# A change to a kernel

A Trainium2 kernel in raw Bass. Each change is traced through the code before it is run; then its result is given, and at the end why.

## The inputs

From the reference program:

~~~python
kernel_name = 'mk_gnn_preln_d2_gnn_r8_27dfb2'
~~~

The reference program's inputs, by name, type and shape:

~~~text
x: float32 [6250, 512]
src: int32 [100000]
dst: int32 [100000]
L0_gnn_W_src: float32 [512, 512]
L0_gnn_b_src: float32 [512]
L0_gnn_W_dst: float32 [512, 512]
L0_gnn_b_dst: float32 [512]
L0_gnn_W_val: float32 [512, 512]
L0_gnn_b_val: float32 [512]
L0_gnn_attn_l: float32 [8, 64]
L0_gnn_attn_r: float32 [8, 64]
L1_gnn_W1: float32 [512, 512]
L1_gnn_b1: float32 [512]
L1_gnn_W2: float32 [512, 512]
L1_gnn_b2: float32 [512]
~~~

## The kernel

This version passes the check below. Parts that the changes do not touch are left out, as marked.

~~~python
import numpy as np
import concourse.bass as bass
from concourse import mybir
from contextlib import ExitStack
F32 = mybir.dt.float32
BF16 = mybir.dt.bfloat16
F16 = mybir.dt.float16
I32 = mybir.dt.int32
ALU = mybir.AluOpType
ACT = mybir.ActivationFunctionType
AX = mybir.AxisListType
ds = bass.ds
P = 128
N, E, D, H = 6250, 100000, 512, 8
F = D // H
KC = D // P
TILES = -(-N // P)
NP = TILES * P
LAST = N - (TILES - 1) * P
J = -(-E // P)
EP = J * P
SLOTS = 8
BANKS = 4
AW = D + H
class Cut:
    def __init__(self, chunks):
        self.chunks = chunks
        self.edges = chunks * P
        self.groups = EP // self.edges
        self.slots = SLOTS // chunks
        unroll = 2 * self.slots
        self.steps = -(-(self.groups + TILES - 1) // unroll) * unroll
        self.blocks = -(-self.steps // P)
CUT = Cut(2)
CHUNK_BLOCKS = -(-J // P)
UNITS = J // 2
RING = (6, 8)
SIXTH = -(-2 ** 16 // 6)
GE = CUT.edges
GROUPS = CUT.groups
SP = CUT.steps
XL = 8
OS = 8
EARLY_X1 = 20
LATE_X1 = 16
IDX = 24
PER_IDX = IDX // 2
GPAD = -(-J // IDX) * IDX
LAG = 2
OFFS = 8
WORD = 1023
MSGS = 3
PAIRS = 3
WB = 12
ROW = 391
ROWS = EP // ROW
SEEK = 7
HALF = 24
XACT = 3
AHEAD = 8
GCOLS = 250
PCOLS = J - GCOLS
PB = -(-PCOLS // P)
Q = 4
ZW = 184
KT = 4
NA = -(-TILES // KT)
EARLY = 16
V1 = 9
V_AT = (V1 + 18, V1 + 25)
EXP_AT = (V1 + 31, V1 + 32)
W_AT = (V1 + 36, V1 + 37, V1 + 37, V1 + 38, V1 + 39, V1 + 39, TILES, TILES)
HT = 4
ER_LOAD = 104
RDEN = 8
XR = 4
SHORT = 3
BIG = 1e38
EPS = 1e-5
SLOPE = 0.2
class Step:
    def __init__(self, k, j, count, inner, turn=None):
        self.k, self.j, self.count, self.inner, self.turn = k, j, count, inner, turn
    def live(self, lag=0):
        return self.inner or 0 <= self.k - lag < self.count
    def past(self, n, lag=0):
        return self.inner or self.k - lag >= n
def pipelined(eng, count, unroll, lag, body, tail=0):
    lo = -(-(lag + unroll) // unroll) * unroll
    hi = lo + (count - tail - lo) // unroll * unroll
    for k in range(lo):
        body(Step(k, k % unroll, count, False, k // unroll))
    if hi > lo:
        with eng.Fori(0, (hi - lo) // unroll) as i:
            for j in range(unroll):
                body(Step(i * unroll + (lo + j), j, count, True, i + lo // unroll))
    for k in range(max(lo, hi), count + lag):
        body(Step(k, k % unroll, count, False, k // unroll))
def build(nc, x, src, dst, W_src, b_src, W_dst, b_dst, W_val, b_val, attn_l, attn_r, W1, b1, W2, b2, out):
    ctx = ExitStack()
    with ctx:
        def sb(name, shape, dt=F32):
            return ctx.enter_context(nc.sbuf_tensor(name, shape, dt))
        def ps(name, shape):
            return ctx.enter_context(nc.psum_tensor(name, shape, F32))
        def sem(name):
            return ctx.enter_context(nc.semaphore(name))
        def dram(name, shape, dt=F32):
            return nc.dram_tensor(name, shape, dt, kind="Internal").ap()
# ... lines 110 to 124 left out
        big = sb("big", [P, TILES * AW])
        edge = sb("edge", [P, 2 * J * H])
        rows_wmat = sb("rows_wmat", [P, SLOTS * AW + KC * (D + 2 * H)])
        rows_w = rows_wmat[:, 0:SLOTS * AW].rearrange("p (s n) -> p s n", n=AW)
        wmat = rows_wmat[:, SLOTS * AW:].rearrange("p (k n) -> p k n", k=KC)
        gat_ring = rows_wmat[:, 0:2 * RING[0] * AW].rearrange("p (s n) -> p s n", n=AW)[:, :, 0:D]
        bias = sb("bias", [P, D])
        ident = sb("ident", [P, P])
        ones = sb("ones", [P, P])
        shift = sb("shift", [P, P])
        last_hot = sb("last_hot", [1, P])
        iota = sb("iota", [P, P])
        node_i = sb("node_i", [P, TILES], I32)
        low_i4 = sb("low_i4", [P, KT], I32)
        low_id = sb("low_id", [P, KT])
        far_id = sb("far_id", [P, 1])
        step_i = sb("step_i", [P, CUT.blocks], I32)
        stepf = sb("stepf", [P, CUT.blocks])
        gidx = sb("gidx", [P, CUT.blocks], I32)
        tile0 = sb("tile0", [P, CUT.blocks])
        pad_i = sb("pad_i", [1, 2, EP - E], I32)
        blr = sb("blr", [P, 2 * H])
        x1_stats = sb("x1_stats", [P, 2, 6])
        mv = sb("mv", [P, 2, 2])
        std = sb("std", [P, 2])
        rstd = sb("rstd", [P, 2])
        nmr = sb("nmr", [P, 2])
        epsc = sb("epsc", [P, 1])
        twoc = sb("twoc", [P, 1])
        eler_hots = sb("eler_hots", [P, TILES * 2 * H])
        src_flat = sb("src_flat", [P, SP + SP // 2 + SP], I32)
        need_i = sb("need_i", [P, CUT.blocks], I32)
        slotcol_i = [sb(f"slotcol_i_{name}", [P, CUT.blocks], I32) for name in ("gat", "gcn")]
        ends_row = sb("ends_row", [1, UNITS + 1], I32)
        src_group = sb("src_group", [P, GPAD], I32)
        ndrel = sb("ndrel", [P, 2 * SP])
        slot_i = sb("slot_i", [1, 8 + CUT.blocks * P], I32)
        hist = sb("hist", [P, TILES])
        dinv = sb("dinv", [P, TILES])
        ind = sb("ind", [P, TILES])
        small = sb("small", [P, 8, TILES])
        er_idx = sb("er_idx", [P, TILES], I32)
        zeros = sb("zeros", [P, ZW])[:, :]
        row_idx = sb("row_idx", [P, 2, IDX], I32)
        need_row = src_flat[0:1, 0:SP // 2]
        slot_row = [src_flat[0:1, SP // 2 + n * SP:SP // 2 + (n + 1) * SP] for n in range(2)]
        edgecols_i = sb("edgecols_i", [P, 2], I32)
        edgecols = sb("edgecols", [P, 2])
        stepcols = sb("stepcols", [P, 6, CUT.blocks])
        tail_st = sb("tail_st", [P, 2, H])
        carry = sb("carry", [P, H])
        el = edge[:, 0:J * H].rearrange("p (j h) -> p j h", h=H)
        top = edge[:, J * H:2 * J * H].rearrange("p (j h) -> p j h", h=H)
        w_step = edge[:, 0:SP * 2 * H].rearrange("p (w q) -> p w q", q=2 * H)
        w_rows = edge[:, SP * 2 * H:SP * 2 * H + 2 * GE * H].rearrange("p (b n) -> p b n", b=2)
        msgs = edge[:, SP * 2 * H:SP * 2 * H + MSGS * 2 * AW].rearrange("p (m c n) -> p m c n", m=MSGS, n=AW)
        gcn_ring = edge[:, 0:2 * RING[1] * D].rearrange("p (s n) -> p s n", n=D)
        xr_ring = edge[:, 0:XR * D].rearrange("p (s n) -> p s n", n=D)
        early_x1 = edge[:, 2 * RING[1] * D:2 * RING[1] * D + 8 * D].rearrange("p (s n) -> p s n", n=D)
        rden = edge[:, SP * 2 * H + 2 * GE * H:SP * 2 * H + 2 * GE * H + TILES * H].rearrange("p (t h) -> p t h", h=H)
        eler = eler_hots[:, :].rearrange("p (t q) -> p t q", q=2 * H)
        onehot = eler_hots[:, 0:4 * P].rearrange("p (b c n) -> p b c n", b=2, c=2)
        dist = eler_hots[:, 4 * P:6 * P].rearrange("p (c n) -> p c n", c=2)
        stat = big[:, TILES * D:TILES * (D + 6)].rearrange("p (t s) -> p t s", s=6)
        ln = small[:, 0:4, :]
        iota_i = small[:, 4:7, :].rearrange("p s t -> p (s t)")[:, 0:P].bitcast(I32)
        W_src_sb = wmat[:, :, 0:D]
        rows = rows_w[:, :, 0:D]
        setup = edge[:, J * H + J:J * H + J + (KC + 4) * D].rearrange("p (s n) -> p s n", n=D)
        W_dst_sb = setup[:, 0:KC, :]
        attn_sb = setup[:, KC:KC + 2, :]
        bsd_sb = setup[:, KC + 2:KC + 4, :]
        seek_ring = edge[:, J * H + J:J * H + J + 2 * SEEK * ROW].bitcast(I32).rearrange("p (s n) -> p s n", n=ROW)
        lasts_i = ends_row[:, 0:ROWS - 1]
        lasts = slot_i[0:1, 0:ROWS - 1].bitcast(F32)
        node, row_of, in_row = small[:, 4, :], small[:, 5, :], small[:, 7, :]
        elerT = rows_w[0:2 * H, 6:8, 0:D]
        b2_row = rows[:, 0, :]
        deg, eps_deg = small[:, 2, :], small[:, 3, :]
        def late_slot(k):
            return 2 * ((UNITS - RING[1] + k % LATE_X1 // 2) % RING[1]) + k % 2
        def x1_early(t):
            return early_x1[:, t, :] if t < 8 else rows[:, t - 8, :] if t < 16 else wmat[:, t - 16, 0:D]
        class Region:
            def __init__(self, ap):
                self.ap, self.at = ap, 0
            def __call__(self, n):
                self.at += n
                assert self.at <= self.ap.shape[1]
                return self.ap[:, self.at - n:self.at]
        part = Region(edge[:, :])
        fold = part(KC * D).rearrange("p (k n) -> p k n", k=KC)
        bfold = part(2 * D).rearrange("p (s n) -> p s n", s=2)
        g_i = [src_group[0:1, 0:GROUPS], src_group[0:1, GROUPS:2 * GROUPS]]
        part = Region(edge[:, 0:PCOLS * H])
        g_row = part(2 * CUT.blocks * P)[0:1, :].rearrange("p (s g) -> p s g", s=2)
        below = part(SEEK * (ROW // 2 + 1)).bitcast(BF16).rearrange("p (s n) -> p s n", s=SEEK)
        g_first = stepcols[:, 2, :]
        g_val = stepcols[:, 3, :].bitcast(BF16).rearrange("p (g v) -> p g v", v=2)
        part = Region(edge[:, J * H:2 * J * H])
        dst_i = part(J).bitcast(I32)
        blk_i = part(J).bitcast(I32)
# ... lines 227 to 254 left out
        def low_blocks():
            whole, rest = divmod(PCOLS, P)
            blocks = [((misc, hist_ps)[lo // BANKS], lo, min(BANKS, whole - lo), P) for lo in range(0, whole, BANKS)]
            return blocks + [(sum_ps[0], whole, 1, rest)] * (rest > 0)
        def ht_out(slot):
            return rows[:, (4, 5, 0, 1)[slot], :]
        def acc(t):
            return big[:, ds(t * AW, D)]
        def first(t):
            return big[:, ds(t * D, D)]
# ... lines 265 to 268 left out
        misc = ps("misc", [P, D])
        sum_ps, half_ps = mm + tr, sm + [hist_ps, misc]
        w_ps = [bank[:, 0:WB * 2 * H].rearrange("p (w q) -> p w q", q=2 * H) for bank in (sum_ps[3], half_ps[3])]
        ends_kept, tabs_kept, tabs_in, chunks_in = map(sem, ("ends_kept", "tabs_kept", "tabs_in", "chunks_in"))
        pad_set, const_set, ident_set, edges_kept, fold_in, edges_in, dst_in = map(sem, (
# ... lines 274 to 305 left out
        for n, (name, c) in enumerate((("gat", 0), ("gcn1", 1), ("gcn2", 1))):
            units = RING[c]
            agg.append(dict(
                weighted=c == 0, units=units, freed=1 + c,
                rows_in=(gat_rows_in, gcn_rows_in)[c], idx_before=[16 * n * batches[b] for b in range(2)],
                rows_before=[32 * (n == 2) * len(range(u, UNITS, units)) for u in range(units)],
# ... lines 312 to 314 left out
        xb_set, w_ps_set, msg_set = sem("xb_set"), sem("w_ps_set"), sem("msg_set")
# ... lines 316 to 330 left out
        def slot_total(t, par, per=16):
            return (t - par) * (per // 2) + per
        def all_landed(eng, pair, count):
            for b in range(2):
                n = sum(1 for k in range(count) if k // AHEAD % 2 == b)
                if n:
                    eng.wait_ge(pair[b], 16 * n)
        def all_kept(eng, pair, per=16):
            eng.wait_ge(pair[0], per * ((TILES + 1) // 2))
            eng.wait_ge(pair[1], per * (TILES // 2))
        def all_placed(eng):
            eng.wait_ge(w_placed, 2 * CUT.blocks)
            eng.wait_ge(w_placed_odd, 2 * CUT.blocks)
        waits_passed = {eng: sem(f"waits_passed_{eng}") for eng in ("pool", "dve")}
        def wait_alone(name, eng, which, value):
            eng.wait_ge(which, value)
            eng.sem_inc(waits_passed[name], 1)
        def on_all(vec):
            return vec.rearrange("(a n) -> a n", a=1).broadcast_to([P, D])
# ... lines 350 to 353 left out
        def _(dve):
            def did(ins):
                prep[0] += 1
                ins.then_inc(dve_prep, 1)
                dve.wait_ge(dve_prep, prep[0])
            def issue(ins):
                prep[0] += 1
                ins.then_inc(dve_prep, 1)
            def settle():
                dve.wait_ge(dve_prep, prep[0])
            def turned():
                pe_steps[0] += 1
                dve.wait_ge(pe_prep, pe_steps[0])
# ... lines 367 to 375 left out
            def statistics(chunks):
                for c in chunks:
                    dve.wait_ge(x_in[c], 16)
                    with dve.Fori(0, 2) as i:
                        for n in range(XL // 2):
                            t = i * (XL // 2) + (c * XL + n)
                            dve.bn_stats(stat[:, t, :], first(t)).then_inc(stat_set, 1)
# ... lines 383 to 415 left out
            def find_rows(g):
                at = slice(g * SEEK, (g + 1) * SEEK)
                if rows_counted[0]:
                    dve.wait_ge(counted, rows_counted[0])
                for t in range(at.start, at.stop):
                    issue(dve.tensor_scalar(below[:, t % SEEK, 0:ROWS - 1], hist_ps[:, 0:ROWS - 1], node[:, t:t + 1], None,
                                            ALU.is_lt, ALU.add, accum_out=row_of[:, t:t + 1]))
                settle()
                did(dve.tensor_copy(er_idx[:, at], row_of[:, at]))
                marks[f"rows{g}"] = prep[0]
            def count_in_rows(g):
                dve.wait_ge(seek_in[g % 2], 16 * SEEK * (g // 2 + 1))
                if rows_counted[0]:
                    dve.wait_ge(counted, rows_counted[0])
                rows_counted[0] += SEEK
                for t in range(g * SEEK, (g + 1) * SEEK):
                    dve.tensor_scalar(below[:, t % SEEK, 0:ROW], seek_ring[:, t % (2 * SEEK), :], node[:, t:t + 1], None,
                                      ALU.is_lt, ALU.add, accum_out=in_row[:, t:t + 1]).then_inc(counted, 1)
# ... lines 434 to 476 left out
            def split(at, to):
                as_is = lambda ap: ap[:, 0:whole * KT, :].rearrange("p (a k) h -> p a k h", k=KT)
                parts = el_parts[:, at, :, :, :]
                return ((parts[:, :, :, 0:whole].rearrange("p k h a -> p a k h"), as_is(to)),
                        (parts[:, 0, :, whole], to[:, whole * KT, :]))
# ... lines 482 to 621 left out
            def scores(at):
                did(dve.tensor_tensor(el[:, at, :], el[:, at, :], top[:, at, :], ALU.add))
                did(dve.scalar_tensor_tensor(el[:, at, :], el[:, at, :], SLOPE, el[:, at, :], ALU.mult, ALU.max))
# ... lines 625 to 664 left out
            def top_local(h):
                issue(dve.tensor_tensor_scan(top[:, late, h], pen[:, late], el[:, late, h], top[:, PCOLS - 1, h:h + 1],
                                             ALU.add, ALU.max))
            carries(top_local, False)
            marks["top"] = prep[0]
            def back_local(h):
                issue(dve.tensor_tensor_scan(top[:, ::-1, h], pen[:, 1:J + 1][:, ::-1], top[:, ::-1, h], -BIG,
                                             ALU.add, ALU.max))
# ... lines 673 to 691 left out
            def load_offs(k):
                return nc.values_load_multi_w_load_instructions(
                    slot_i[0:1, ds(k, OFFS)], engines=(mybir.EngineType.DVE,), min_val=0,
                    max_val=(TILES - 1) * AW, skip_runtime_bounds_check_because="clamped when the table is made")[1]
            def aggregate_weighted(a):
                offs, need, slot = [None], [None], [None]
                def step(s):
# ... lines 699 to 708 left out
                    if s.live():
                        weights = w_ps[s.j // WB][:, s.j % WB, :].rearrange("p (c h) -> p c h", c=2)
                        if s.j % WB == 0:
                            dve.wait_ge(w_ps_set, s.turn * 2 + (s.j // WB + 1))
                        if s.j % 2 == 0:
                            dve.wait_ge(a["rows_ready"], need[0][s.j % OFFS // 2] & WORD)
# ... lines 715 to 718 left out
                    if s.live(LAG):
                        w, bank = s.k - LAG, (s.j - LAG) % PAIRS
                        dve.wait_ge(a["step_sum"], w + 1)
                        if s.past(1, LAG):
                            dve.wait_ge(a["acc_added"], 2 * w)
                        o = offs[0][s.j % OFFS]
                        for half, bank_ps in enumerate((sum_ps[bank], half_ps[bank])):
                            part = big[:, ds(o + half * (AW // 2), AW // 2)]
                            dve.tensor_tensor(part, part, bank_ps[:, 0:AW // 2], ALU.add).then_inc(a["acc_added"], 1)
                pipelined(dve, SP, 2 * WB, LAG, step)
            def aggregate(a):
                offs = [None]
                def step(s):
                    if s.j % OFFS == 0:
                        offs[0] = load_offs(s.k)
                    if s.live(LAG):
                        w, bank = s.k - LAG, (s.j - LAG) % BANKS
                        dve.wait_ge(a["step_sum"], w + 1)
                        if s.past(1, LAG):
                            dve.wait_ge(a["acc_added"], w)
                        o = offs[0][s.j % OFFS]
                        dve.tensor_tensor(big[:, ds(o, D)], big[:, ds(o, D)], sum_ps[bank][:, :], ALU.add).then_inc(a["acc_added"], 1)
                pipelined(dve, SP, OFFS, LAG, step)
            dve.wait_ge(tabs_in, 64)
            dve.wait_ge(big_zeroed, 1)
            aggregate_weighted(agg[0])
            def bank_out(m, s, lag):
                if s.live(lag):
                    t, par = s.k - lag, (s.j - lag) % 2
                    dve.wait_ge(m["turned"], t + 1)
                    if s.past(2, lag):
                        dve.wait_ge(m["summed"], t - 1)
                    dve.tensor_copy(rows[:, 4 + par, :], tr[par][:, :]).then_inc(m["hT_set"], 1)
            dve.wait_ge(bval_in, 16)
            dve.wait_ge(agg[0]["acc_added"], 2 * SP)
            den = big[:, :].rearrange("p (t n) -> p t n", n=AW)[:, :, D:AW]
            def invert(lo, hi, before):
                dve.tensor_scalar(rden[:, lo:hi, :], den[:, lo:hi, :], 1e-16, None, ALU.max).then_inc(rden_set, 1)
                dve.wait_ge(rden_set, before + 1)
                dve.reciprocal(rden[:, lo:hi, :], rden[:, lo:hi, :]).then_inc(rden_set, 1)
                dve.wait_ge(rden_set, before + 2)
            invert(0, RDEN, 0)
            def begin_tile(s):
                t = s.k
                a_t = acc(t).rearrange("p (h f) -> p h f", f=F)
                dve.tensor_tensor(a_t, a_t, rden[:, t, :].unsqueeze(2).to_broadcast([P, H, F]),
                                  ALU.mult).then_inc(xr_scaled, 1)
                dve.wait_ge(xr_in[s.j], (t - s.j) * (16 // XR) + (16 + xr_before[s.j]))
                dve.scalar_tensor_tensor(xr_ring[:, s.j, :], bias[:, :], ind[:, ds(t, 1)], xr_ring[:, s.j, :],
                                         ALU.mult, ALU.add).then_inc(xb_set, 1)
            def tile_moments(t, par):
                wait_alone("dve", dve, x1_set, t + 1)
                dve.bn_stats(x1_stats[:, par, :], acc(t)).then_inc(x1_stat, 1)
                wait_alone("dve", dve, x1_stat, t + 1)
                dve.bn_aggr(mv[:, par, :], x1_stats[:, par, :]).then_inc(x1_var, 1)
            def tile_scale(t, par, reused):
                dve.wait_ge(x1_std, t + 1)
                if reused:
                    dve.wait_ge(mids[0]["h_set"], t - 1)
                dve.reciprocal(rstd[:, par:par + 1], std[:, par:par + 1]).then_inc(x1_rstd, 1)
                dve.wait_ge(x1_rstd, t + 1)
                dve.tensor_scalar(nmr[:, par:par + 1], mv[:, par, 0:1], rstd[:, par:par + 1], -1.0,
                                  ALU.mult, ALU.mult).then_inc(x1_nmr, 1)
# ... lines 782 to 802 left out
            def between(s):
                if s.live():
                    t = s.k
                    dve.scalar_tensor_tensor(acc(t), acc(t), dinv[:, ds(t, 1)], bias[:, :],
                                             ALU.mult, ALU.add).then_inc(mids[1]["y_set"], 1)
                bank_out(mids[1], s, 2)
                if s.live(4):
                    t = s.k - 4
                    dve.wait_ge(mids[1]["seeded"], t + 1)
                    dve.scalar_tensor_tensor(acc(t), b2_row, small[:, 6, ds(t, 1)], acc(t),
                                             ALU.mult, ALU.add).then_inc(b_added, 1)
# ... lines 814 to 817 left out
            def finish(t, x1):
                dve.wait_ge(relu_set, t + 1)
                dve.tensor_tensor(acc(t), acc(t), x1, ALU.add).then_inc(out_set, 1)
# ... lines 821 to 829 left out
        def load_x(eng, c):
            eng.dma_start(big[:, c * XL * D:(c + 1) * XL * D].rearrange("p (t d) -> p t d", d=D),
                          x[c * XL * P:(c + 1) * XL * P, :].rearrange("(t p) d -> p t d", p=P)).then_inc(x_in[c], 16)
        @block.sync
        def _(sp):
# ... lines 835 to 845 left out
            def load_firsts(s):
                with nc.allow_non_contiguous_dma(reason="first and last dst of every group"):
                    sp.dma_start(g_i[s], dst_rows[:, s * (GE - 1):s * (GE - 1) + 1].rearrange(
                        "g e -> e g")).then_inc(firsts_in, 16)
# ... lines 850 to 881 left out
            sp.wait_ge(eler_set, 2)
            sp.dma_start(el_tab.rearrange("(t p) h -> p t h", p=P), eler[:, :, 0:H]).then_inc(el_kept, 16)
            sp.dma_start(er_node.rearrange("(t p) h -> p t h", p=P), eler[:, :, H:2 * H]).then_inc(er_kept, 16)
            sp.dma_start(er_tab[0:EP, :].rearrange("(p j) h -> p (j h)", j=J).rearrange("p (r n) -> p r n", n=ZW),
                         zeros.unsqueeze(1).to_broadcast([P, J * H // ZW, ZW])).then_inc(er_zeroed, 16)
# ... lines 887 to 901 left out
            def load_tabs():
                sp.wait_ge(ends_kept, 16)
                sp.wait_ge(tabs_kept, 48)
                sp.dma_start(ends_row[:, 0:UNITS], ends_tab).then_inc(tabs_in, 16)
                for n in range(2):
                    sp.dma_start(slot_row[n], slot_tab[n].rearrange("b p -> (b p)")[0:SP].rearrange(
                        "(a n) -> a n", a=1)).then_inc(tabs_in, 16)
                with nc.allow_non_contiguous_dma(reason="the count of every second step"):
                    sp.dma_start(need_row, need_tab.rearrange("b p -> (b p)")[0:SP].rearrange(
                        "(a n two) -> a n two", a=1, two=2)[:, :, 1]).then_inc(tabs_in, 16)
            def load_idx(at, b):
                sp.dma_start(row_idx[:, b, :], src_group[:, ds(at, IDX)]).then_inc(idx_in[b], 16)
            def load_x1(k):
                done = x1_in[0] if k < LATE_X1 else x1_in[1 + (k - LATE_X1) // 2]
                t = k + EARLY_X1
                sp.dma_start(gcn_ring[:, late_slot(k), :], x1_tab[t * P:(t + 1) * P, :]).then_inc(done, 16)
# ... lines 918 to 943 left out
            def load_low(s):
                if s.past(4):
                    sp.wait_ge(src_hot_set, (s.k - 3) * (KT - 1))
                    sp.wait_ge(far_dist, s.k - 3)
                if not s.inner and s.k == ER_LOAD:
                    all_landed(sp, er_scattered, TILES)
                    sp.dma_start(er.rearrange("p j h -> p (j h)"),
                                 er_tab[0:EP, :].rearrange("(p j) h -> p (j h)", j=J)).then_inc(er_in, 16)
                sp.dma_start(low_all[:, s.j, :], low_tab[ds(s.k * Q, Q), :].rearrange("q n -> (q n)").rearrange(
                    "(a n) -> a n", a=1).broadcast_to([P, Q * P])).then_inc(low_in[s.j], 16)
# ... lines 954 to 963 left out
            for half, at in enumerate(halves):
                at = slice(at.start * H, at.stop * H)
                sp.wait_ge(w_exp, half + 1)
                sp.dma_start(by_part[:, at], edge[:, at]).then_inc(w_kept, 16)
            sp.wait_ge(tabs_in, 64)
            relay(agg[0], msg_set)
            load_idx(0, 0)
            sp.wait_ge(msg_set, SP)
            sp.wait_ge(agg[0]["onehot_set"], SP)
            def load_xr(t, slot):
                sp.dma_start(xr_ring[:, slot, :], x[ds(t * P, P), :]).then_inc(xr_in[slot], 16)
            for t in range(2):
                load_xr(t, t)
# ... lines 977 to 979 left out
            def keep_table(m, tab, s, lag):
                if s.live(lag):
                    t, par = s.k - lag, (s.j - lag) % 2
                    sp.wait_ge(m["tab_set"], t + 1)
                    sp.dma_start(tab[ds(t * P, P), :], rows[:, 6 + par, :]).then_inc(m["kept"][par], 16)
            def residual(s):
                if s.live(2):
                    t = s.k - 2
                    sp.wait_ge(x1_set, t + 1)
                    sp.dma_start(x1_tab[ds(t * P, P), :], acc(t)).then_inc(x1_kept[s.j % 2], 16)
                    ahead = t + XR
                    if s.inner or ahead < TILES - 1:
                        load_xr(ahead, (s.j + 2) % XR)
                    elif ahead == TILES - 1:
                        sp.dma_start(xr_ring[0:LAST, ahead % XR, :], x[ahead * P:N, :]).then_inc(xr_in[ahead % XR], 16)
                keep_table(mids[0], h2_tab, s, 5)
# ... lines 996 to 1007 left out
            def between(s):
                keep_table(mids[1], h3_tab, s, 0)
# ... lines 1010 to 1023 left out
        def _(pool):
# ... lines 1025 to 1055 left out
            def collect_dst():
                pool.wait_ge(dve_prep, marks["gidx"])
                for b in range(CUT.blocks):
                    pool.indirect_dma_start(dst_i_of[:, b, :], None, dst_rows,
                                            bass.IndirectOffsetOnAxis(ap=gidx[:, b:b + 1], axis=0)).then_inc(stepdst_in, 16)
            pool.wait_ge(el_kept, 16)
            pool.wait_ge(edges_in, 16)
            def collect(lo, hi):
                for n in range(lo, hi):
                    if n % AHEAD == 0 and n >= 2 * AHEAD:
                        pool.wait_ge(el_in[n // AHEAD % 2], n // (2 * AHEAD) * (16 * AHEAD))
                    at = PCOLS + n
                    pool.indirect_dma_start(el[:, at, :], None, el_tab, bass.IndirectOffsetOnAxis(
                        ap=src_flat[:, at:at + 1], axis=0)).then_inc(el_in[n // AHEAD % 2], 16)
# ... lines 1070 to 1072 left out
            for t in range(TILES):
                if t % AHEAD == 0 and t >= 2 * AHEAD:
                    pool.wait_ge(er_scattered[t // AHEAD % 2], t // (2 * AHEAD) * (16 * AHEAD))
                pool.indirect_dma_start(er_tab, bass.IndirectOffsetOnAxis(ap=er_idx[:, t:t + 1], axis=0),
                                        eler[:, t, H:2 * H], None).then_inc(er_scattered[t // AHEAD % 2], 16)
            collect_dst()
            pool.wait_ge(er_kept, 16)
# ... lines 1080 to 1092 left out
                def step(s):
                    g, u, b = s.k, s.j % a["units"], s.j // PER_IDX
                    if s.past(a["units"]):
                        wait_alone("pool", pool, a["slot_free"], g - a["units"] + 1)
                    if s.j % PER_IDX == 0:
                        wait_alone("pool", pool, idx_in[b], s.turn * 16 + (16 + a["idx_before"][b]))
                    for i in range(2):
                        n = s.j % PER_IDX * 2 + i
                        pool.indirect_dma_start(
                            ring[:, 2 * u + i, :], None, tab,
                            bass.IndirectOffsetOnAxis(ap=row_idx[:, b, n:n + 1], axis=0)).then_inc(a["rows_in"][u], 16)
# ... lines 1104 to 1107 left out
            def residual(s):
                if s.live():
                    t = s.k
                    wait_alone("pool", pool, xr_scaled, t + 1)
                    wait_alone("pool", pool, xb_set, t + 1)
                    pool.tensor_tensor(acc(t), acc(t), xr_ring[:, s.j, :], ALU.add).then_inc(x1_set, 1)
# ... lines 1114 to 1120 left out
        def _(act):
# ... lines 1122 to 1124 left out
            act.activation(std[:, 0:1], epsc[:, 0:1], ACT.Sqrt)
            def load_ht(t, slot):
                act.dma_start(ht_ring[:, slot, :], ht_tab[ds(t, 1), :, :].rearrange("a p n -> p (a n)")).then_inc(ht_in[slot], 16)
            def deviations(n, at):
                act.wait_ge(ln_set, 9 * n + 7)
                act.activation(ln[:, 3, at], ln[:, 1, at], ACT.Sqrt, bias=epsc[:, 0:1]).then_inc(std_set, 1)
                act.wait_ge(ln_set, 9 * n + 9)
            deviations(0, slice(0, HALF))
            for k in range(TILES + 6):
                if k == HALF:
                    deviations(1, slice(HALF, TILES))
                if k < TILES:
                    t = k
                    if t >= 2:
                        act.wait_ge(h_turned, t - 1)
                    act.activation(rows[:, 2 + t % 2, :], first(t), ACT.Relu,
                                   bias=ln[:, 1, t:t + 1], scale=ln[:, 2, t:t + 1]).then_inc(h_set, 1)
                if 1 <= k <= TILES:
# ... lines 1143 to 1147 left out
                    act.activation(ht_out(t % HT), tr[t % 2][:, :], ACT.Copy).then_inc(hT_set, 1)
                if k >= 6 and (k - 6) % 4 == 0:
                    q = (k - 6) // 4
                    n = min(4, TILES - 4 * q)
# ... lines 1152 to 1160 left out
            def value(s):
                t, par = s.k, s.j % 2
                act.wait_ge(v_sum, t + 1)
                if s.past(2):
                    act.wait_ge(v_kept[par], slot_total(t - 2, par))
                act.activation(rows[:, par, :], sm[par][:, :], ACT.Copy).then_inc(v_set, 1)
                if s.inner or t + HT < TILES:
                    load_ht(t + HT, s.j)
                act.wait_ge(v_set, t + 1)
                act.dma_start(v_tab[ds(t * P, P), :], rows[:, par, :]).then_inc(v_kept[par], 16)
# ... lines 1171 to 1173 left out
            def far(s):
                g, par = s.k, s.j % 2
                act.wait_ge(low_in[s.j], (g - s.j) * 4 + (16 + low_before[s.j]))
                act.activation(src_far[:, par, :], low_all[:, s.j, :], ACT.Abs, bias=far_id[:, 0:1]).then_inc(far_dist, 1)
                act.wait_ge(far_dist, g + 1)
                if s.past(2):
                    act.wait_ge(el_summed, g - 1)
                act.activation(src_hot[:, par, KT - 1, :], src_far[:, par, :], ACT.Relu,
                               bias=ones[:, 0:1], scale=-1.0).then_inc(far_set, 1)
            pipelined(act, PCOLS // Q, 4, 0, far)
            def exponentials(half):
                at = halves[half]
                act.wait_ge(dve_prep, marks[f"arg{half}"])
                act.activation(el[:, at, :], el[:, at, :], ACT.Exp).then_inc(w_exp, 1)
            def place_odd(n):
                b, lo = divmod(n, 2)
                n_w, q = min(P, SP - b * P), 2 * lo + 1
                if n == 0:
                    act.wait_ge(dve_prep, marks["tables"])
                    act.wait_ge(w_kept, 32)
                act.wait_ge(w_turned, 4 * b + q + 1)
                act.activation(w_step[:, b * P:b * P + n_w, 4 * q:4 * q + 4],
                               tr[1][:, :].rearrange("p (q w) -> p w q", q=4)[:, 0:n_w, :], ACT.Copy).then_inc(w_placed_odd, 1)
            for t in range(V1, TILES + 1):
                for n in range(2):
                    if t == EXP_AT[n]:
                        exponentials(n)
                for n, at in enumerate(W_AT):
                    if t == at:
                        place_odd(n)
                if t < TILES:
                    value(Step(t, t % HT, TILES, False))
            def weights_out(n, b):
                at = ds(n * WB, WB) if isinstance(n, int) and n * WB + WB <= SP or not isinstance(n, int) else slice(n * WB, SP)
                n_w = WB if not isinstance(n, int) else min(WB, SP - n * WB)
                act.activation(w_ps[b][:, 0:n_w, :], w_step[:, at, :], ACT.Copy).then_inc(w_ps_set, 1)
            def make_onehots(a):
                def step(s):
                    n = s.k
                    if s.past(1):
                        act.wait_ge(a["onehot_set"], n)
                    for c in range(2):
                        act.activation(dist[:, c, :], iota[:, :], ACT.Abs,
                                       bias=ndrel[:, ds(n * 2 + c, 1)]).then_inc(a["dist_set"], 1)
                    act.wait_ge(a["dist_set"], 2 * n + 2)
                    if s.past(2):
                        act.wait_ge(a["step_sum"], n - 1)
                    if a["weighted"]:
                        act.activation(msgs[:, s.j % MSGS, :, D:AW], w_step[:, ds(n, 1), :].rearrange("p w (c h) -> p (w c) h", c=2),
                                       ACT.Copy)
                    act.activation(onehot[:, s.j % 2, :, :], dist[:, :, :], ACT.Relu,
                                   bias=ones[:, 0:1], scale=-1.0).then_inc(a["onehot_set"], 1)
                    if a["weighted"] and s.j % WB == 2:
                        half = s.j // WB
                        batch = s.turn * 2 + (half + 1)
                        if s.inner or batch * WB < SP:
                            weights_out(batch, (half + 1) % 2)
                if a["weighted"]:
                    pipelined(act, SP, 2 * WB, 0, step, tail=2 * WB)
                else:
                    pipelined(act, SP, 4, 0, step)
            all_placed(act)
            weights_out(0, 0)
            make_onehots(agg[0])
            def table_out(m, s, lag):
                if s.live(lag):
                    t, par = s.k - lag, (s.j - lag) % 2
                    act.wait_ge(m["summed"], t + 1)
                    if s.past(2, lag):
                        act.wait_ge(m["kept"][par], slot_total(t - 2, par))
                    act.activation(rows[:, 6 + par, :], mm[par][:, :], ACT.Copy).then_inc(m["tab_set"], 1)
                    if m is mids[0]:
                        act.wait_ge(x1_kept[par], slot_total(t, par))
                    act.activation(acc(t), mm[par][:, :], ACT.Copy, scale=2.0).then_inc(m["seeded"], 1)
            def normalized(t, par, reused):
                act.wait_ge(x1_nmr, t + 1)
                if reused:
                    act.wait_ge(mids[0]["turned"], t - 1)
                act.activation(rows[:, 2 + par, :], acc(t), ACT.Relu,
                               bias=nmr[:, par:par + 1], scale=rstd[:, par:par + 1]).then_inc(mids[0]["h_set"], 1)
            def residual(s):
                first_tiles = not s.inner and s.k < SHORT + 2
                if s.live(1):
                    t, par = s.k - 1, (s.j - 1) % 2
                    act.wait_ge(x1_var, t + 1)
                    act.activation(std[:, par:par + 1], mv[:, par, 1:2], ACT.Sqrt,
                                   bias=eps_deg[:, ds(t, 1)], scale=deg[:, ds(t, 1)]).then_inc(x1_std, 1)
                if first_tiles and 1 <= s.k <= SHORT:
                    normalized(s.k - 1, (s.k - 1) % 2, s.k >= 3)
                if s.live(2) and not (first_tiles and s.k - 2 < SHORT):
                    normalized(s.k - 2, s.j % 2, s.past(2, 2))
                table_out(mids[0], s, 4)
            pipelined(act, TILES, 2, 4, residual)
            make_onehots(agg[1])
            def between(s):
                if s.live(1):
                    t, par = s.k - 1, (s.j - 1) % 2
                    act.wait_ge(mids[1]["y_set"], t + 1)
                    if s.past(2, 1):
                        act.wait_ge(mids[1]["turned"], t - 1)
                    act.activation(rows[:, 2 + par, :], acc(t), ACT.Relu,
                                   scale=dinv[:, ds(t, 1)]).then_inc(mids[1]["h_set"], 1)
                table_out(mids[1], s, 3)
# ... lines 1277 to 1279 left out
            def finish(s):
                act.activation(acc(s.k), acc(s.k), ACT.Relu, scale=dinv[:, ds(s.k, 1)]).then_inc(relu_set, 1)
            pipelined(act, TILES, 7, 0, finish)
        @block.tensor
        def _(pe):
            pe.wait_ge(ident_set, 2)
            pe.wait_ge(dve_prep, marks["lasts"])
            pe.matmul(hist_ps[:, 0:ROWS - 1], ones[0:1, :], lasts, start=True, stop=True).then_inc(pe_prep, 1)
            def turn(bank, slot, done):
                for k in range(KC):
                    last = nc.tensor.transpose(bank[:, k * P:(k + 1) * P], rows[:, slot, k * P:(k + 1) * P], ident[:, :])
                last.then_inc(done, 1)
            def product(bank, slot, rhs, done):
                for k in range(KC):
                    last = nc.tensor.matmul(bank, rows[:, slot, k * P:(k + 1) * P], rhs(k), start=(k == 0), stop=(k == KC - 1))
                last.then_inc(done, 1)
            for k in range(TILES + 8):
# ... lines 1297 to 1302 left out
                if 1 <= k <= TILES:
# ... lines 1304 to 1307 left out
                    pe.wait_ge(hT_set, t + 1)
                    if n == 0 and q >= 2:
                        pe.wait_ge(elerT_set, q - 1)
                    for kc in range(KC):
                        last = pe.matmul(sm[q % 2][0:2 * H, n * P:(n + 1) * P], wmat[:, kc, D:D + 2 * H],
                                         ht_out(t % HT)[:, kc * P:(kc + 1) * P], start=(kc == 0), stop=(kc == KC - 1))
                    last.then_inc(eler_sum, 1)
                if k >= 8 and k % 4 == 0:
                    q = k // 4 - 2
                    pe.wait_ge(elerT_set, q + 1)
# ... lines 1318 to 1322 left out
            def value(s):
                t, par = s.k, s.j % 2
                pe.wait_ge(ht_in[s.j], (t - s.j) * 4 + 32)
                if s.past(2):
                    pe.wait_ge(v_set, t - 1)
                for k in range(KC):
                    last = pe.matmul(sm[par][:, :], ht_ring[:, s.j, k * P:(k + 1) * P], wmat[:, k, 0:D],
                                     start=(k == 0), stop=(k == KC - 1))
                last.then_inc(v_sum, 1)
            values_done = [0]
            def values(n):
                for t in range(values_done[0], values_done[0] + n):
                    value(Step(t, t % HT, TILES, False))
                values_done[0] += n
# ... lines 1337 to 1343 left out
            pe.wait_ge(dve_prep, marks["hist"])
            for bank, lo, n, rows_in in low_blocks():
                for b in range(n):
                    at = (lo + b) * P
                    last = pe.transpose(bank[0:rows_in, b * P:(b + 1) * P], low_f[:, at:at + rows_in], ident[:, :])
            last.then_inc(pe_prep, 1)
            values(1)
# ... lines 1351 to 1370 left out
            def pick(s):
                g, par, bank = s.k, s.j % 2, s.j
                pe.wait_ge(src_hot_set, (g + 1) * (KT - 1))
                pe.wait_ge(far_set, g + 1)
                if s.past(4):
                    pe.wait_ge(el_masked, g - 3)
                for q in range(Q):
                    for kt in range(KT):
                        for part in range(3):
                            last = pe.matmul(sum_ps[bank][:, q * NA * H:(q + 1) * NA * H],
                                             src_hot[:, par, kt, q * P:(q + 1) * P], el_parts[:, part, kt, :, :],
                                             start=(kt == 0 and part == 0), stop=(kt == KT - 1 and part == 2))
                last.then_inc(el_summed, 1)
            pipelined(pe, PCOLS // Q, 4, 0, pick)
            def turn_blocks():
                turns = [4] * (CUT.blocks // 2) + [min(4, CHUNK_BLOCKS - b) for b in range(0, CHUNK_BLOCKS, 4)]
                for i, n in enumerate(turns):
                    pe.wait_ge(dve_prep, marks[f"block{i}"])
                    for k in range(n):
                        last = pe.transpose(tr[i % 2][:, k * P:(k + 1) * P], b_f[:, i % 2, k * P:(k + 1) * P], ident[:, :])
                    last.then_inc(pe_prep, 1)
                    if i in (0, 2):
                        values(1)
# ... lines 1394 to 1402 left out
                    if i >= 2:
                        pe.wait_ge((w_placed, w_placed_odd)[i % 2], i // 2)
                    for k in range(4):
                        c, h = divmod(4 * q + k, H)
                        last = pe.transpose(tr[i % 2][:, k * P:(k + 1) * P], halves[:, c, h, :], ident[:, :])
                    last.then_inc(w_turned, 1)
            for n in range(2):
                values(V_AT[n] - values_done[0])
                pe.wait_ge(dve_prep, marks["ends"][n])
                for i in range(2):
                    last = pe.transpose(misc[0:H, i * P:(i + 1) * P], tail_st[:, i, :], ident[:, :])
                last.then_inc(pe_prep, 1)
                pe.wait_ge(dve_prep, marks["carried"][n])
                lo = n
                pe.transpose(misc[:, 2 * P:2 * P + H], carry_row[:, 2, lo:lo + P], ident[0:H, 0:H]).then_inc(pe_prep, 1)
            for n, at in enumerate(W_AT):
                values(at - values_done[0])
                turn_weights(n)
            def aggregate_weighted(a):
                def step(s):
                    w, bank = s.k, s.j % PAIRS
                    pe.wait_ge(a["onehot_set"], w + 1)
                    pe.wait_ge(msg_set, w + 1)
                    if s.past(PAIRS):
                        pe.wait_ge(a["acc_added"], 2 * (w - PAIRS + 1))
                    for n in range(2):
                        for bank_ps, lo, hi in ((sum_ps[bank], 0, AW // 2), (half_ps[bank], AW // 2, AW)):
                            last = pe.matmul(bank_ps[:, 0:hi - lo], onehot[:, s.j % 2, n, :], msgs[:, s.j % MSGS, n, lo:hi],
                                             start=(n == 0), stop=(n == 1))
                    last.then_inc(a["step_sum"], 1)
                pipelined(pe, SP, 4 * PAIRS, 0, step)
            def aggregate(a):
                need, slot = [None], [None]
                def step(s):
                    w, bank = s.k, s.j % BANKS
                    if s.j == 0:
                        _, need[0] = nc.values_load_multi_w_load_instructions(
                            need_row[:, ds(s.turn * (OFFS // 2), OFFS // 2)], engines=(mybir.EngineType.PE,),
                            min_val=1, max_val=UNITS, skip_runtime_bounds_check_because="clamped when the table is made")
                        _, slot[0] = nc.values_load_multi_w_load_instructions(
                            slot_row[1][:, ds(w, OFFS)], engines=(mybir.EngineType.PE,), min_val=0,
                            max_val=(RING[1] - 1) * 2 * D, skip_runtime_bounds_check_because="masked when the table is made")
                    if s.j % 2 == 0:
                        pe.wait_ge(a["rows_ready"], need[0][s.j // 2] & WORD)
                    pe.wait_ge(a["onehot_set"], w + 1)
                    if s.past(BANKS):
                        pe.wait_ge(a["acc_added"], w - BANKS + 1)
                    for n in range(2):
                        last = pe.matmul(sum_ps[bank][:, :], onehot[:, s.j % 2, n, :], edge[:, ds(slot[0][s.j] + n * D, D)],
                                         start=(n == 0), stop=(n == 1))
                    last.then_inc(a["step_sum"], 1)
                pipelined(pe, SP, OFFS, 0, step)
            all_placed(pe)
            pe.wait_ge(v_set, TILES)
            aggregate_weighted(agg[0])
            def dense_layer(m, lag):
                pe.wait_ge(m["w_in"], 16)
                def step(s):
                    if s.live(lag):
                        t, par = s.k - lag, (s.j - lag) % 2
                        pe.wait_ge(m["h_set"], t + 1)
                        if s.past(2, lag):
                            pe.wait_ge(m["hT_set"], t - 1)
                        turn(tr[par], 2 + par, m["turned"])
                    if s.live(lag + 1):
                        t, par = s.k - lag - 1, (s.j - lag - 1) % 2
                        pe.wait_ge(m["hT_set"], t + 1)
                        if s.past(2, lag + 1):
                            pe.wait_ge(m["seeded"], t - 1)
                        product(mm[par][:, :], 4 + par, lambda k: wmat[:, k, 0:D], m["summed"])
                pipelined(pe, TILES, 2, lag + 1, step)
            dense_layer(mids[0], 0)
            pe.wait_ge(tabs_in, 64)
            aggregate(agg[1])
            dense_layer(mids[1], 0)
            aggregate(agg[2])
_INS = ["x", "src", "dst", "L0_gnn_W_src", "L0_gnn_b_src", "L0_gnn_W_dst", "L0_gnn_b_dst", "L0_gnn_W_val", "L0_gnn_b_val",
        "L0_gnn_attn_l", "L0_gnn_attn_r", "L1_gnn_W1", "L1_gnn_b1", "L1_gnn_W2", "L1_gnn_b2"]
def kernel(**inputs):
    import concourse.bacc as bacc
    from concourse.bass_utils import run_bass_kernel_spmd as run
    nc = bacc.Bacc("TRN2", target_bir_lowering=False, num_devices=1)
    arrays, args = {}, []
    for name in _INS:
        a = np.ascontiguousarray(inputs[name])
        arrays[name] = a
        args.append(nc.dram_tensor(name, a.shape, mybir.dt.from_np(a.dtype), kind="ExternalInput").ap())
    out = nc.dram_tensor("out", [N, D], F32, kind="ExternalOutput").ap()
    build(nc, *args, out)
    return run(nc, [arrays], core_ids=[0]).results[0]["out"]
~~~

## The check

Each version is built for the chip and then run in the instruction-level simulator with its race detector on. The run must end, and the outputs must be finite and agree with the reference within bounds. A version can fail by a data race, a semaphore race, a deadlock, NaN or inf, wrong values, a read of memory that it has not written, or a refusal by the build. The simulator fills memory that was never written with NaN and refuses most reads of bytes that still belong to an earlier tile.

## Change 1, to the kernel above

~~~diff
--- before.py
+++ after.py
@@ -49,7 +49,8 @@
 LAG = 2
 OFFS = 8
 WORD = 1023
-MSGS = 3
+MSGS = 4
+HOTS = 4
 PAIRS = 3
 WB = 12
 ROW = 391
@@ -151,7 +152,7 @@
         nmr = sb("nmr", [P, 2])
         epsc = sb("epsc", [P, 1])
         twoc = sb("twoc", [P, 1])
-        eler_hots = sb("eler_hots", [P, TILES * 2 * H])
+        eler_hots = sb("eler_hots", [P, max(TILES * 2 * H, (2 * HOTS + 2) * P)])
         src_flat = sb("src_flat", [P, SP + SP // 2 + SP], I32)
         need_i = sb("need_i", [P, CUT.blocks], I32)
         slotcol_i = [sb(f"slotcol_i_{name}", [P, CUT.blocks], I32) for name in ("gat", "gcn")]
@@ -182,9 +183,9 @@
         xr_ring = edge[:, 0:XR * D].rearrange("p (s n) -> p s n", n=D)
         early_x1 = edge[:, 2 * RING[1] * D:2 * RING[1] * D + 8 * D].rearrange("p (s n) -> p s n", n=D)
         rden = edge[:, SP * 2 * H + 2 * GE * H:SP * 2 * H + 2 * GE * H + TILES * H].rearrange("p (t h) -> p t h", h=H)
-        eler = eler_hots[:, :].rearrange("p (t q) -> p t q", q=2 * H)
-        onehot = eler_hots[:, 0:4 * P].rearrange("p (b c n) -> p b c n", b=2, c=2)
-        dist = eler_hots[:, 4 * P:6 * P].rearrange("p (c n) -> p c n", c=2)
+        eler = eler_hots[:, 0:TILES * 2 * H].rearrange("p (t q) -> p t q", q=2 * H)
+        onehot = eler_hots[:, 0:2 * HOTS * P].rearrange("p (b c n) -> p b c n", b=HOTS, c=2)
+        dist = eler_hots[:, 2 * HOTS * P:(2 * HOTS + 2) * P].rearrange("p (c n) -> p c n", c=2)
         stat = big[:, TILES * D:TILES * (D + 6)].rearrange("p (t s) -> p t s", s=6)
         ln = small[:, 0:4, :]
         iota_i = small[:, 4:7, :].rearrange("p s t -> p (s t)")[:, 0:P].bitcast(I32)
@@ -1216,14 +1217,14 @@
                         act.activation(dist[:, c, :], iota[:, :], ACT.Abs,
                                        bias=ndrel[:, ds(n * 2 + c, 1)]).then_inc(a["dist_set"], 1)
                     act.wait_ge(a["dist_set"], 2 * n + 2)
-                    if s.past(2):
-                        act.wait_ge(a["step_sum"], n - 1)
+                    if s.past(HOTS):
+                        act.wait_ge(a["step_sum"], n - HOTS + 1)
                     if a["weighted"]:
                         act.activation(msgs[:, s.j % MSGS, :, D:AW], w_step[:, ds(n, 1), :].rearrange("p w (c h) -> p (w c) h", c=2),
                                        ACT.Copy)
-                    act.activation(onehot[:, s.j % 2, :, :], dist[:, :, :], ACT.Relu,
+                    act.activation(onehot[:, s.j % HOTS, :, :], dist[:, :, :], ACT.Relu,
                                    bias=ones[:, 0:1], scale=-1.0).then_inc(a["onehot_set"], 1)
-                    if a["weighted"] and s.j % WB == 2:
+                    if a["weighted"] and s.j % WB == HOTS:
                         half = s.j // WB
                         batch = s.turn * 2 + (half + 1)
                         if s.inner or batch * WB < SP:
@@ -1427,7 +1428,7 @@
                         pe.wait_ge(a["acc_added"], 2 * (w - PAIRS + 1))
                     for n in range(2):
                         for bank_ps, lo, hi in ((sum_ps[bank], 0, AW // 2), (half_ps[bank], AW // 2, AW)):
-                            last = pe.matmul(bank_ps[:, 0:hi - lo], onehot[:, s.j % 2, n, :], msgs[:, s.j % MSGS, n, lo:hi],
+                            last = pe.matmul(bank_ps[:, 0:hi - lo], onehot[:, s.j % HOTS, n, :], msgs[:, s.j % MSGS, n, lo:hi],
                                              start=(n == 0), stop=(n == 1))
                     last.then_inc(a["step_sum"], 1)
                 pipelined(pe, SP, 4 * PAIRS, 0, step)
@@ -1448,7 +1449,7 @@
                     if s.past(BANKS):
                         pe.wait_ge(a["acc_added"], w - BANKS + 1)
                     for n in range(2):
-                        last = pe.matmul(sum_ps[bank][:, :], onehot[:, s.j % 2, n, :], edge[:, ds(slot[0][s.j] + n * D, D)],
+                        last = pe.matmul(sum_ps[bank][:, :], onehot[:, s.j % HOTS, n, :], edge[:, ds(slot[0][s.j] + n * D, D)],
                                          start=(n == 0), stop=(n == 1))
                     last.then_inc(a["step_sum"], 1)
                 pipelined(pe, SP, OFFS, 0, step)
~~~

### Trace

1. Hunks in order.
- Constants: `MSGS` 3 to 4, new `HOTS = 4`.
- `eler_hots` grows to `max(784, 1280)` columns.
- `eler` is cut to columns 0:784. `onehot` becomes 0:1024 with four buffers, and `dist` moves to 1024:1280.
- `msgs`, through `MSGS`, becomes edge columns 7040:11200.
- `make_onehots`: the `step_sum` wait changes, the buffer index changes, and the `weights_out` trigger moves from `s.j % WB == 2` to 4.
- Both PE aggregates index `onehot` with `s.j % HOTS`.

2. Sizes. TILES=49, J=782, GROUPS=391, SP=ceil(439/8)*8=440, AW=520. `edge` has 12512 columns. `msgs` starts at 440*16=7040 and needs 4*1040=4160, so it ends at 11200 and fits. `eler` reshapes 784 into 49x16. `onehot` reshapes 1024 into 4x2x128, and `dist` reshapes 256 into 2x128. The shapes close.

3. Space. `eler_hots` grows by 1984 bytes. The visible sum in bytes: big 101920, edge 50048, rows_wmat 25088, bias 2048, four 128-column tensors 2048, last_hot 512, pad_i 768, eler_hots 5120, src_flat 4400, ends_row 1568, src_group 3168, ndrel 3520, slot_i 2080, small 1568, hist/dinv/ind 588, zeros 736, and about 900 for the rest. That is about 206080 against roughly 212992 (the Trainium skill's SBUF page: about 208 KiB usable per partition). About 6.7 KiB is left before any tensor in the left-out lines. No overflow is visible.

4. Does `msgs[3]` (10160:11200) meet another live view? `w_rows` is 7040:11136 and `rden` is 7040+4096=11136 to 11528. So msgs now overlaps rden in 11136:11200, which is exactly `rden[:, 0:8]`, the part that `invert(0, RDEN, 0)` writes. Before the change msgs ended at 10160. The last user of slot 3 is step 439 (439%4=3). DVE runs `dve.wait_ge(agg[0]["acc_added"], 2 * SP)` before `invert`. The 880th add follows a wait for `step_sum` 440, which comes on the last matmul of step 439. That matmul followed `onehot_set` 440 and `msg_set` 440. All writers and readers of msgs precede rden. The overlap is ordered.

5. Earlier contents under `msgs[3]`. For `w_rows`, ACT calls `all_placed(act)` before any one-hot. Each placement follows a `w_turned` wait, so the transposes of w_rows have finished. Columns 11136:11200 lie in `top`, rows about 610 to 617. The DVE scans over top precede the exponentials, because ACT waits `dve_prep` at `marks["arg..."]`. DVE's own msgs writes come later in its program, past its wait for `w_ps_set`, which ACT raises only after `all_placed(act)` and the exponentials. `turn_weights` and the load of w_rows are left out, but the old msgs[1] and msgs[2] already lay on w_rows' second half and needed the same order. The visible waits cover the new columns.

6. Earlier contents under the wider `onehot`. Old views ended at 768, so eler tile 48 (768:784) was never overwritten. Now buffer 3 (768:1024) takes it at step 3. Its readers are the el_kept and er_kept DMAs, the scatter of t=48, and the table work of pick. The first two DMAs read all tiles, and Pool waits `el_kept` and `er_kept`. The scatter of tile 48 is a separate DMA. `all_landed(sp, er_scattered, TILES)` includes it: k=48 has 48//8%2=0, so pair[0] is awaited at 25*16 and pair[1] at 24*16. The `er` load follows, then the DVE scores, then ACT's exp wait. Part of that DVE wait is in left-out lines, but the scores consume er. Ordered.

7. Buffer indices across unrolls. ACT weighted has unroll 24, PE weighted 12 and DVE weighted 24; GCN ACT has 4 and GCN PE 8. All are multiples of 4, so `s.j % 4` equals the step modulo 4 everywhere. PE weighted also needs 12%3=0 for `PAIRS`, and that holds. ACT step 437 in the tail has j=5, giving slot 1. PE step 437 has j=437%12=5, also slot 1. They agree.

8. ACT reuse wait. At n=4 it waits `step_sum` 1, so step 0's matmuls have finished before onehot[0] and msgs[0] columns D:AW are rewritten. At n=100 it waits 97, so steps up to 96 are done. At 439 it waits 436, so step 435 is done. Inner steps have k>=24 for weighted and k>=4 for GCN (lo=4), so `past` true inside the loop is correct. At n=4 in GCN the value is 1. The msgs write sits after this wait and has the same depth, 4. Closed.

9. DVE's msgs write is partly left out. From the printed lines: before step k, the lag part of step k-1 waited `step_sum` >= k-2, so steps up to k-3 are finished. Slot k%4 last served step k-4, which is included. Whether the hidden lines add a wait or not, order holds. If that slot index uses `MSGS`, 24%4=0 keeps it in phase. Reading `msgs` before it is full is closed by PE's `onehot_set` and `msg_set` waits.

10. `dist` is still one buffer. ACT waits `onehot_set` n before rewriting it and `dist_set` 2n+2 before reading it. Unchanged and complete.

11. `weights_out` refill. The suspicion is that the looser wait lets ACT overwrite a w_ps bank that DVE still reads. At n=24t+4, batch 2t+1 goes to `w_ps[1]`, last read for steps 24t-12 to 24t-1. ACT has waited `step_sum` >= n-3 = 24t+1, so step 24t's matmuls are done. They needed `msg_set` 24t+1, so DVE has finished the product for step 24t and all before it. At n=16, step_sum 13 frees `w_ps[0]` of steps 0 to 11. The trigger moved by exactly the two steps by which the wait loosened. This also matters for PSUM collisions: DVE then reads the other bank, and matmuls use sum_ps[0..2] and half_ps[0..2].

12. Batches in the tail. lo=24, hi=24+392//24*24=408. Inner batches reach turn 16, half 1: batch 34, slice 408:420, inside 440. k=412 gives batch 35 (420:432) and k=424 gives batch 36 (432:440, n_w=8). k=436 gives batch 37, 444>=440, skipped. All 37 batches appear, and DVE's last wait at k=432 is turn 18: 37. It is met.

13. Deadlock? DVE step 12 needs w_ps_set 2, issued by ACT after one-hot 4, which needs only step_sum 1. Step 24 needs batch 2 at n=16, step_sum 13. Producers lead consumers by eight steps. ACT running four ahead adds no backward edge.

14. Between aggregations. agg[1] fills onehot 0 to 3 with no wait, but ACT first passed the residual waits on `x1_var`, which follow DVE's wait for agg[0]'s 880 adds. For agg[2], ACT passes `y_set` in `between`; DVE issued those after waiting `step_sum` 440 in agg[1]. The four buffers are free. SP's xr loads over w_step wait onehot_set 440, and the last weights_out (n=424) precedes that in ACT order.

15. Operands. No new engine or memory pairing appears. `onehot[:, slot, :, :]` and `dist[:, :, :]` are both 2x128 fp32 in SBUF.

16. Weighing. The riskiest new access is rden over `msgs[3]`, closed by `dve.wait_ge(agg[0]["acc_added"], 2 * SP)`. Next is the w_ps refill, closed by the paired shift of trigger and wait. What remains is left-out views and unseen space. The forecast is a pass.

Verdict before the run: it passes the check (chance of passing: 90 in 100).

### Result

The version passed the check. It also gave the right result on a Trainium2 chip.

## Why change 1 passed

A near version failed with a data race:

~~~text
PsumBankConflict: PSUM bank conflict (core 0): Activation WRITE(tr1) and the earlier DVE READ(tr1) both use PSUM bank 3, partitions 0-31, and nothing orders them: the earlier instruction is DVE instruction #1184 and engine Activation is only synchronized with DVE instructions through #1181.
Prior Instruction I-1521 : DVE TensorTensor out=[dt.float32@edge_set+10160:[[12512, 128], [520, 2], [1, 512]]] in=[dt.float32@rows_wmat_set:R[DVE_tmp_1524][[6272, 128], [520, 2], [1, 512]], dt.float32@tr1_set+176:[[512, 128], [1, 16], [0, 64]]] op=AluOpType.mult  update:S[msg_set]++1
[cut]
~~~

From that version to this one:

~~~diff
--- before.py
+++ after.py
@@ -1225,5 +1225,5 @@
                     act.activation(onehot[:, s.j % HOTS, :, :], dist[:, :, :], ACT.Relu,
                                    bias=ones[:, 0:1], scale=-1.0).then_inc(a["onehot_set"], 1)
-                    if a["weighted"] and s.j % WB == 2:
+                    if a["weighted"] and s.j % WB == HOTS:
                         half = s.j // WB
                         batch = s.turn * 2 + (half + 1)
~~~

The riskiest place is the refill of the two weight banks. `w_ps[0]` is `sum_ps[3]`, which is `tr[1]`, the message's `tr1`. ACT has no wait of its own before `weights_out`; it relies on the `step_sum` wait earlier in the same step.

That wait is now `act.wait_ge(a["step_sum"], n - HOTS + 1)`. With the trigger at `s.j % WB == HOTS`, batch 2 is written at n=16 after `step_sum` 13. Step 12's matmuls waited `msg_set` 13, so DVE's products for steps 0 to 11, the readers of `w_ps[0]`, are finished.

The near version kept the trigger at 2. Batch 2 then came at n=14 after `step_sum` 11, which covers products 0 to 10 only. The message shows the missing one. Its read starts at `tr1_set+176`, and 176 = 11*16, window place 11. It writes `edge_set+10160`, which is `msgs[3]`, and 11%4=3. The message prints the DVE read and names the ACT write only by `tr1`; the one line that differs moves only the `weights_out` call, and moving it removes the fault, so the write is that one.

The original kernel was protected at n=14 by `n - 1`, which is 13. The rule is in the message: nothing orders two engines on one bank and quadrant. The Trainium skill's PSUM page calls this a hardware error. The chip result is reported only for the passing version; the near version's behaviour on a chip is not run.

The trace in hindsight. Step 11 decided it: it paired the trigger with the loosened wait and reached `step_sum` 13 at n=16, the real cause.

Step 3 is false in "about 900 for the rest": the remaining printed small tensors come to 1100 bytes, so the sum is 206280 and about 6 KiB is left. Step 5 is false in "the old msgs[1] and msgs[2] already lay on w_rows' second half": `msgs[1]` is columns 8080:9120 and the second half starts at 9088, so 1008 of its 1040 columns lie in the first half.

Steps 5, 6 and 9 rested partly on left-out lines; the pass raises no race there. It also settles the space doubt of step 3.

To carry over. When a ring is deepened and its reuse wait is loosened, find every other write on that engine that relied on the same wait, here the `w_ps` refill, and recount which reads the looser value still covers at the trigger step.
